# A change to a kernel

A Trainium2 kernel in Tile for eight cores. Each change is traced through the code before it is run; then its result is given, and at the end why.

## The inputs

From the reference program:

~~~python
kernel_name = 'mk_xattn_seq_d2_seqx_r4_f3fdea'
~~~

The reference program's inputs, by name, type and shape, before any split over the cores:

~~~text
x: bfloat16 [16, 256, 256]
ctx_1024: bfloat16 [16, 77, 256]
L0_xattn_sa_norm_w: bfloat16 [256]
L0_xattn_sa_wq: bfloat16 [256, 256]
L0_xattn_sa_wk: bfloat16 [256, 256]
L0_xattn_sa_wv: bfloat16 [256, 256]
L0_xattn_sa_wo: bfloat16 [256, 256]
L0_xattn_ca_norm_w: bfloat16 [256]
L0_xattn_ca_wq: bfloat16 [256, 256]
L0_xattn_ca_wk: bfloat16 [256, 256]
L0_xattn_ca_wv: bfloat16 [256, 256]
L0_xattn_ca_wo: bfloat16 [256, 256]
L0_xattn_mlp_norm_w: bfloat16 [256]
L0_xattn_w_gate: bfloat16 [256, 1024]
L0_xattn_w_up: bfloat16 [256, 1024]
L0_xattn_w_down: bfloat16 [1024, 256]
L1_xattn_norm1_w: bfloat16 [256]
L1_xattn_norm1_b: bfloat16 [256]
L1_xattn_norm2_w: bfloat16 [256]
L1_xattn_norm2_b: bfloat16 [256]
L1_xattn_norm3_w: bfloat16 [256]
L1_xattn_norm3_b: bfloat16 [256]
L1_xattn_gamma1: bfloat16 [256]
L1_xattn_gamma2: bfloat16 [256]
L1_xattn_fc1_w: bfloat16 [4, 256]
L1_xattn_fc1_b: bfloat16 [4]
L1_xattn_fc2_w: bfloat16 [256, 4]
L1_xattn_fc2_b: bfloat16 [256]
~~~

## The kernel

This version passes the check below.

~~~python
from concourse import mybir
from concourse.masks import make_identity
from concourse.libnrt import PhysicalAddress
from concourse.replica_groups import get_dma_mask_from_physical, logical_to_physical_core_id
F32 = mybir.dt.float32
F16 = mybir.dt.float16
BF16 = mybir.dt.bfloat16
AF = mybir.ActivationFunctionType
OP = mybir.AluOpType
AX = mybir.AxisListType
NK = 77
KP = 80
SHIFT = 45.0
DEN_LO, DEN_HI = 1e-30, 1e33
def input_shard_spec():
    ax = ("core_a", "core_b", "hbm")
    return {"x": (ax, None, None), "ctx_1024": (ax, None, None)}
def kernel(tc, ins, outs):
    nc = tc.nc
    out = outs[0]
    PE, V, A, G, SP = nc.tensor, nc.vector, nc.scalar, nc.gpsimd, nc.sync
    L0, L1 = "L0_xattn_", "L1_xattn_"
    with (
        tc.tile_pool(name="const", bufs=1) as cp,
        tc.tile_pool(name="work", bufs=1) as wp,
        tc.tile_pool(name="pt", bufs=5) as ptp,
        tc.psum_pool(name="ps_s", bufs=2) as ps_s,
        tc.psum_pool(name="ps_m", bufs=2) as ps_m,
        tc.psum_pool(name="ps_o", bufs=2) as ps_o,
    ):
        every = [cp.tile([128, 8, 256], BF16, name=f"every{k}") for k in range(4)]
        with tc.collective(replica_groups=[list(range(8))], shared_outs=[e[:] for e in every], sems=4) as cc:
            with tc.block(name="main", schedule_with_timeline_sim=True):
                A.preload_act_table_set("natural_log_exp_and_others")
                x_sb = cp.tile([128, 2, 2, 256], BF16, name="x_sb")
                def bcast(name, parts):
                    t = cp.tile([parts, 256], BF16, name="bc_" + name)
                    SP.dma_start(out=t[:], in_=ins[name][:].partition_broadcast(parts))
                    return t
                def wload(name, k=2):
                    n = ins[name].shape[1]
                    t = cp.tile([128, k, n], BF16, name="w_" + name)
                    SP.dma_start(out=t[:], in_=ins[name][:, :].rearrange("(c p) n -> p c n", p=128))
                    return t
                for b in range(2):
                    SP.dma_start(out=x_sb[:, b], in_=ins["x"][b].rearrange("(t p) d -> p t d", p=128))
                sa_w = bcast(L0 + "sa_norm_w", 128)
                wq = wload(L0 + "sa_wq")
                wk = wload(L0 + "sa_wk")
                wv = wload(L0 + "sa_wv")
                ctx_sb = cp.tile([NK, 2, 256], BF16, name="ctx_sb")
                SP.dma_start(out=ctx_sb[:], in_=ins["ctx_1024"][:, :, :].rearrange("b k d -> k b d"))
                wk2 = wload(L0 + "ca_wk")
                wv2 = wload(L0 + "ca_wv")
                wo = wload(L0 + "sa_wo")
                ca_w = bcast(L0 + "ca_norm_w", 128)
                wq2 = wload(L0 + "ca_wq")
                wo2 = wload(L0 + "ca_wo")
                mlp_w = bcast(L0 + "mlp_norm_w", 128)
                wg = wload(L0 + "w_gate")
                wu = wload(L0 + "w_up")
                wd = wload(L0 + "w_down", k=8)
                n1w = bcast(L1 + "norm1_w", NK)
                n1b = bcast(L1 + "norm1_b", NK)
                rows = cp.tile([16, 256], BF16, name="rows")
                G.memset(rows[:], 0.0)
                SP.dma_start(out=rows[0:4, :], in_=ins[L1 + "fc1_w"][:, :])
                for i, n in enumerate(["norm2_w", "norm2_b", "norm3_w", "norm3_b", "gamma1", "gamma2", "fc2_b"]):
                    SP.dma_start(out=rows[4 + i:5 + i, :], in_=ins[L1 + n][:].unsqueeze(0))
                fc2 = cp.tile([128, 2, 4], BF16, name="fc2")
                SP.dma_start(out=fc2[:], in_=ins[L1 + "fc2_w"][:, :].rearrange("(c p) k -> p c k", p=128))
                b1 = cp.tile([128, 4], BF16, name="b1")
                SP.dma_start(out=b1[:], in_=ins[L1 + "fc1_b"][:].partition_broadcast(128))
                n2w = bcast(L1 + "norm2_w", 128)
                mhalf = cp.tile([128, 2], F32, name="mhalf")
                V.memset(mhalf[:], -0.5)
                eps6 = cp.tile([128, 1], F32, name="eps6")
                V.memset(eps6[:], 1e-6)
                nshift = cp.tile([128, 1], F32, name="nshift")
                V.memset(nshift[:], -SHIFT)
                idf = cp.tile([128, 128], F32, name="idf")
                make_identity(nc, idf[:])
                idh = cp.tile([128, 128], F16, name="idh")
                V.tensor_copy(out=idh[:], in_=idf[:])
                idb = cp.tile([128, 128], BF16, name="idb")
                V.tensor_copy(out=idb[:], in_=idf[:])
                mask = cp.tile([128, 2], F32, name="mask")
                V.tensor_reduce(out=mask[:], in_=idf[:].rearrange("q (g p d) -> q p g d", p=2, d=16),
                                axis=AX.XY, op=OP.add)
                sel4 = cp.tile([128, 4], F32, name="sel4")
                V.tensor_reduce(out=sel4[:], in_=idf[:].rearrange("q (g j) -> q j g", j=32)[:, 0:4, :],
                                axis=AX.X, op=OP.add)
                sel = cp.tile([128, 4, 128], BF16, name="sel")
                G.tensor_scalar(out=sel[:], in0=sel4[:].unsqueeze(2).to_broadcast([128, 4, 128]),
                                scalar1=-1.0, scalar2=None, op0=OP.mult)
                ones_m = cp.tile([128, 128], F32, name="ones_m")
                G.memset(ones_m[:], 1.0 / 256.0)
                ones_c = cp.tile([128, 1], F32, name="ones_c")
                G.memset(ones_c[:], 1.0)
                ones_b = cp.tile([128, 1], BF16, name="ones_b")
                G.memset(ones_b[:], 1.0)
                ones_r = cp.tile([1, 128], F16, name="ones_r")
                G.memset(ones_r[:], 1.0)
                mqz = [[cp.tile([128, 2, 4, 32], BF16, name=f"mqz{b}")] for b in range(2)]
                vaz = [cp.tile([128, 2, 16, 17], F16, name=f"vaz{b}") for b in range(2)]
                for b in range(2):
                    G.memset(mqz[b][0][:], 0.0)
                    G.memset(vaz[b][:, :, :, 16:17], 1.0)
                def rsqrt_eps(dst, src, eps, scale=1.0):
                    P = dst.shape[0]
                    V.tensor_scalar(out=dst, in0=src, scalar1=scale, scalar2=eps, op0=OP.mult, op1=OP.add)
                    G.tensor_tensor(out=dst, in0=dst, in1=mhalf[0:P, :], op=OP.pow)
                def transpose_to(dst, srcs, idn, dt):
                    pt = ps_m.tile([128, 2, 256], dt, name="tp", tag="mm")
                    for c in range(2):
                        for t in range(2):
                            PE.transpose(pt[:, c, t * 128:(t + 1) * 128], srcs(c, t), idn[:])
                    V.tensor_copy(out=dst, in_=pt[:])
                def rmsnorm_T(b, src, wb, nm):
                    sq = wp.tile([128, 2, 256], F32, name="sq", tag=f"sq{b}")
                    ss = wp.tile([128, 2], F32, name="ss", tag=f"ss{b}")
                    rs = wp.tile([128, 2], F32, name="rs", tag=f"rs{b}")
                    hn = wp.tile([128, 2, 256], F16, name="hn", tag=f"hn{b}")
                    hT = wp.tile([128, 2, 256], F16, name="hT" + nm, tag=f"hT{nm}{b}")
                    pt = ps_m.tile([128, 2, 2, 128], F16, name="tp", tag="mm")
                    for t in range(2):
                        if t == 0:
                            A.activation(out=sq[:, 0], in_=src[:, 0], func=AF.Square, accum_out=ss[:, 0:1])
                        else:
                            V.scalar_tensor_tensor(out=sq[:, 1], in0=src[:, 1], scalar=1.0, in1=src[:, 1], op0=OP.mult,
                                                   op1=OP.mult, accum_out=ss[:, 1:2])
                        A.activation(out=rs[:, t:t + 1], in_=ss[:, t:t + 1], func=AF.Ln, scale=1.0 / 256.0, bias=eps6[:])
                        A.activation(out=rs[:, t:t + 1], in_=rs[:, t:t + 1], func=AF.Exp, scale=-0.5)
                    for t in range(2):
                        V.scalar_tensor_tensor(out=hn[:, t], in0=src[:, t], scalar=rs[:, t:t + 1], in1=wb[:],
                                               op0=OP.mult, op1=OP.mult)
                        for c in range(2):
                            PE.transpose(pt[:, t, c], hn[:, t, c * 128:(c + 1) * 128], idh[:])
                        (V.tensor_copy if t else A.copy)(out=hT[:].rearrange("d c (t q) -> d t c q", t=2)[:, t], in_=pt[:, t])
                    return hT
                def projT(w, hT, n):
                    p = ps_m.tile([128, 2, n], F32, name="pj", tag="mm")
                    for c in range(2):
                        for kc in range(2):
                            PE.matmul(p[:, c], lhsT=w[:, kc, c * 128:(c + 1) * 128], rhs=hT[:, kc],
                                      start=(kc == 0), stop=(kc == 1))
                    return p
                def masked(dst, p):
                    V.tensor_scalar(out=dst[:, 0], in0=p[:], scalar1=mask[:, 0:1], scalar2=None, op0=OP.mult)
                    A.activation(out=dst[:, 1], in_=p[:], func=AF.Copy, scale=mask[:, 1:2])
                def mT_from(b, mq):
                    pm = ps_m.tile([128, 256], BF16, name="pmT", tag="mm")
                    for t in range(2):
                        PE.transpose(pm[:, t * 128:(t + 1) * 128], mq[:, t].rearrange("q g j -> q (g j)"), idb[:])
                    mT = wp.tile([128, 256], BF16, name="mT", tag=f"mT{b}")
                    V.tensor_copy(out=mT[:], in_=pm[:])
                    return mT
                rall = cp.tile([128, 72], F32, name="rall")
                rsa = rall[:, 0:64].rearrange("q (b c t h) -> q b c t h", b=2, c=2, t=2)
                okm = cp.tile([128, 72], F32, name="okm")
                oks = cp.tile([128, 2], F32, name="oks")
                okn = cp.tile([1, 1], mybir.dt.int32, name="okn")
                LATE = 68
                def in_range(cols, dst):
                    V.tensor_scalar(out=okm[:, cols], in0=rall[:, cols], scalar1=1.0 / DEN_HI, scalar2=None, op0=OP.is_ge)
                    V.scalar_tensor_tensor(out=okm[:, cols], in0=rall[:, cols], scalar=1.0 / DEN_LO, in1=okm[:, cols],
                                           op0=OP.is_le, op1=OP.mult, accum_out=dst)
                def guard():
                    in_range(slice(0, LATE), oks[:, 0:1])
                    with tc.high_priority(offset=60):
                        in_range(slice(LATE, 72), oks[:, 1:2])
                        pc = ps_o.tile([1, 1], F32, name="pok", tag="po")
                        for i in range(2):
                            PE.matmul(pc[:], lhsT=oks[:, i:i + 1], rhs=ones_c[:], start=(i == 0), stop=(i == 1))
                        V.tensor_copy(out=okn[:], in_=pc[:])
                def norm_half(b, po, c, on, oT, r=None):
                    if r is None:
                        r = wp.tile([128, 2, 8], F32, name="rden", tag=f"rden{b}")
                    V.reciprocal(out=r[:], in_=po[:, :, :, 16])
                    pt = ps_o.tile([128, 2, 128], F16, name="tpo", tag="po")
                    for t in range(2):
                        V.tensor_tensor(out=on[:, t, c * 128:(c + 1) * 128].rearrange("q (h d) -> q h d", d=16),
                                        in0=po[:, t, :, 0:16], in1=r[:, t].unsqueeze(2).to_broadcast([128, 8, 16]), op=OP.mult)
                        PE.transpose(pt[:, t], on[:, t, c * 128:(c + 1) * 128], idh[:])
                    if c == 0:
                        V.tensor_copy(out=oT[:, c], in_=pt[:].rearrange("d t q -> d (t q)"))
                    else:
                        A.copy(out=oT[:, c, 0:128], in_=pt[:, 0])
                        V.tensor_copy(out=oT[:, c, 128:256], in_=pt[:, 1])
                def out_proj(b, oT, w_o, resid, hname):
                    p = ps_m.tile([128, 2, 256], F32, name="pwo", tag="mm")
                    h = wp.tile([128, 2, 256], F32, name=hname, tag=f"{hname}{b}")
                    for t in range(2):
                        for c in range(2):
                            PE.matmul(p[:, t], lhsT=oT[:, c, t * 128:(t + 1) * 128], rhs=w_o[:, c],
                                      start=(c == 0), stop=(c == 1))
                    for t in range(2):
                        V.tensor_tensor(out=h[:, t], in0=p[:, t], in1=resid[:, t], op=OP.add)
                    return h
                v4 = "p c (b k) -> p c b k"
                cT = cp.tile([128, 2, 2 * KP], BF16, name="cT")
                k2m = cp.tile([128, 2, 2, 2 * KP], F16, name="k2m")
                v2 = cp.tile([NK, 2, 16, 17], F16, name="v2")
                st = cp.tile([NK, 2, 6], F32, name="st1")
                mv = cp.tile([NK, 2, 2], F32, name="mv1")
                rs1 = cp.tile([NK, 2], F32, name="rs1")
                xn = cp.tile([NK, 2, 256], F32, name="xn")
                xl = cp.tile([NK, 2, 256], F16, name="xl")
                XT = cp.tile([128, 2, 2 * KP], F16, name="XT")
                XwT = cp.tile([128, 2, 2 * KP], F16, name="XwT")
                col = cp.tile([128, 2, 16], F32, name="col")
                colh = cp.tile([128, 2, 16], BF16, name="colh")
                kb = cp.tile([1, 2 * KP], F16, name="kb")
                Y = cp.tile([NK, 2, 5], F16, name="Y")
                kbc = cp.tile([NK, 2], F32, name="kbc")
                W2T = cp.tile([128, 2, 5], F32, name="W2T")
                W2c = cp.tile([128, 2, 5], F32, name="W2c")
                MT = cp.tile([128, 2, 6], F32, name="MT")
                A6 = cp.tile([6, 6], F16, name="A6")
                pr2 = cp.tile([128, 2, 5, 5], F32, name="pr2")
                gram = cp.tile([128, 5, 5], F32, name="gram")
                RT = cp.tile([128, 2, 11], F32, name="RT")
                R5 = cp.tile([5, 256], F16, name="R5")
                R6 = cp.tile([6, 256], F16, name="R6")
                def prep1():
                    V.memset(cT[:], 0.0)
                    pt = ps_m.tile([128, 2, 2 * KP], BF16, name="pct", tag="mm")
                    for c in range(2):
                        for b in range(2):
                            PE.transpose(pt[:, c, b * KP:b * KP + NK], ctx_sb[:, b, c * 128:(c + 1) * 128],
                                         idb[0:NK, 0:NK])
                    V.tensor_copy(out=cT[:].rearrange(v4, b=2)[:, :, :, 0:NK], in_=pt[:].rearrange(v4, b=2)[:, :, :, 0:NK])
                    masked(k2m, projT(wk2, cT, 2 * KP))
                    G.memset(v2[:, :, :, 16:17], 1.0)
                    p = ps_m.tile([NK, 2, 256], F32, name="pv2", tag="mm")
                    for b in range(2):
                        for kc in range(2):
                            PE.matmul(p[:, b], lhsT=cT[:, kc, b * KP:b * KP + NK], rhs=wv2[:, kc],
                                      start=(kc == 0), stop=(kc == 1))
                    V.tensor_copy(out=v2[:, :, :, 0:16], in_=p[:].rearrange("k b (h d) -> k b h d", d=16))
                    yield
                def prep2():
                    for b in range(2):
                        V.bn_stats(out=st[:, b], in_=ctx_sb[:, b])
                        V.bn_aggr(out=mv[:, b], in_=st[:, b])
                    rsqrt_eps(rs1[:], mv[:, :, 1], 1e-5)
                    for b in range(2):
                        V.tensor_scalar(out=xn[:, b], in0=ctx_sb[:, b], scalar1=mv[:, b, 0:1], scalar2=rs1[:, b:b + 1],
                                        op0=OP.subtract, op1=OP.mult)
                        G.tensor_tensor(out=xn[:, b], in0=xn[:, b], in1=n1w[:], op=OP.mult)
                        G.tensor_tensor(out=xl[:, b], in0=xn[:, b], in1=n1b[:], op=OP.add)
                    V.memset(XT[:], 0.0)
                    pt = ps_m.tile([128, 2, 2 * KP], F16, name="pxt", tag="mm")
                    for c in range(2):
                        for b in range(2):
                            PE.transpose(pt[:, c, b * KP:b * KP + NK], xl[:, b, c * 128:(c + 1) * 128], idh[0:NK, 0:NK])
                    V.tensor_copy(out=XT[:].rearrange(v4, b=2)[:, :, :, 0:NK], in_=pt[:].rearrange(v4, b=2)[:, :, :, 0:NK])
                    yield
                    pr = ps_m.tile([128, 2, 16], BF16, name="prow", tag="mm")
                    for c in range(2):
                        PE.transpose(pr[:, c], rows[:, c * 128:(c + 1) * 128], idb[0:16, 0:16])
                    V.tensor_copy(out=col[:], in_=pr[:])
                    V.tensor_copy(out=colh[:], in_=pr[:])
                    for c in range(2):
                        V.tensor_scalar(out=XwT[:, c], in0=XT[:, c], scalar1=col[:, c, 4:5], scalar2=None, op0=OP.mult)
                    pk = ps_m.tile([1, 2 * KP], F32, name="pkb", tag="mm")
                    for c in range(2):
                        PE.matmul(pk[:], lhsT=colh[:, c, 5:6], rhs=XT[:, c], start=(c == 0), stop=(c == 1))
                    V.tensor_copy(out=kb[:], in_=pk[:])
                    py = ps_m.tile([NK, 2, 6], F32, name="py", tag="mm")
                    for b in range(2):
                        for c in range(2):
                            PE.matmul(py[:, b], lhsT=XT[:, c, b * KP:b * KP + NK], rhs=colh[:, c, 0:6],
                                      start=(c == 0), stop=(c == 1))
                    G.memset(Y[:, :, 4:5], 1.0)
                    V.tensor_tensor(out=Y[:, :, 0:4], in0=py[:, :, 0:4], in1=b1[0:NK].unsqueeze(1).to_broadcast([NK, 2, 4]),
                                    op=OP.add)
                    V.tensor_scalar(out=kbc[:], in0=py[:, :, 5], scalar1=1.0 / 16.0, scalar2=None, op0=OP.mult)
                    yield
                    V.tensor_copy(out=W2T[:, :, 0:4], in_=fc2[:])
                    V.tensor_copy(out=W2T[:, :, 4:5], in_=col[:, :, 10:11])
                    pw = ps_m.tile([128, 5], F32, name="pw", tag="mm")
                    for c in range(2):
                        PE.matmul(pw[:], lhsT=ones_m[:], rhs=W2T[:, c], start=(c == 0), stop=(c == 1))
                    for c in range(2):
                        V.tensor_tensor(out=W2c[:, c], in0=W2T[:, c], in1=pw[:], op=OP.subtract)
                    V.tensor_tensor(out=MT[:, :, 0:5], in0=W2c[:], in1=col[:, :, 6:7].to_broadcast([128, 2, 5]), op=OP.mult)
                    V.tensor_copy(out=MT[:, :, 5:6], in_=col[:, :, 7:8])
                    pa = ps_m.tile([6, 6], F32, name="pa", tag="mm")
                    for c in range(2):
                        PE.matmul(pa[:], lhsT=MT[:, c], rhs=MT[:, c], start=(c == 0), stop=(c == 1))
                    V.tensor_scalar(out=A6[:], in0=pa[:], scalar1=1.0 / 16.0, scalar2=None, op0=OP.mult)
                    for c in range(2):
                        V.tensor_tensor(out=pr2[:, c], in0=W2c[:, c].unsqueeze(2).to_broadcast([128, 5, 5]),
                                        in1=W2c[:, c].unsqueeze(1).to_broadcast([128, 5, 5]), op=OP.mult)
                    yield
                    pg = ps_m.tile([128, 25], F32, name="pg", tag="mm")
                    for c in range(2):
                        PE.matmul(pg[:], lhsT=ones_m[:], rhs=pr2[:, c].rearrange("p a b -> p (a b)"),
                                  start=(c == 0), stop=(c == 1))
                    V.tensor_copy(out=gram[:].rearrange("p a b -> p (a b)"), in_=pg[:])
                    V.tensor_scalar(out=gram[:, 4, 4:5], in0=gram[:, 4, 4:5], scalar1=1e-5, scalar2=None, op0=OP.add)
                    yield
                    V.tensor_tensor(out=RT[:, :, 0:5], in0=W2T[:], in1=col[:, :, 9:10].to_broadcast([128, 2, 5]), op=OP.mult)
                    V.tensor_tensor(out=RT[:, :, 4:5], in0=RT[:, :, 4:5], in1=col[:, :, 5:6], op=OP.add)
                    V.tensor_tensor(out=RT[:, :, 5:11], in0=MT[:], in1=col[:, :, 8:9].to_broadcast([128, 2, 6]), op=OP.mult)
                    V.tensor_tensor(out=RT[:, :, 5:11], in0=RT[:, :, 5:11], in1=col[:, :, 9:10].to_broadcast([128, 2, 6]),
                                    op=OP.mult)
                    for (lo, hi, dst) in ((0, 5, R5), (5, 11, R6)):
                        prt = ps_m.tile([hi - lo, 256], F32, name="prt", tag="mm")
                        for c in range(2):
                            PE.transpose(prt[:, c * 128:(c + 1) * 128], RT[:, c, lo:hi], idf[:])
                        V.tensor_copy(out=dst[:], in_=prt[:])
                    yield
                mine = [cp.tile([128, 512], BF16, name=f"mine{b}") for b in range(2)]
                def self_attn(b, res, use_max=False):
                    hT = rmsnorm_T(b, x_sb[:, b], sa_w, "a")
                    yield
                    qT = wp.tile([128, 2, 256], F16, name="qT", tag=f"qT{b}")
                    km = wp.tile([128, 2, 2, 256], F16, name="km", tag=f"km{b}")
                    va = vaz[b]
                    def qk(c):
                        pqk = ps_m.tile([128, 2, 256], F32, name="pqk", tag="mm")
                        for i, w in enumerate((wq, wk)):
                            for kc in range(2):
                                PE.matmul(pqk[:, i], lhsT=w[:, kc, c * 128:(c + 1) * 128], rhs=hT[:, kc],
                                          start=(kc == 0), stop=(kc == 1))
                        V.tensor_copy(out=qT[:, c], in_=pqk[:, 0])
                        V.tensor_scalar(out=km[:, 0, c], in0=pqk[:, 1], scalar1=mask[:, 0:1], scalar2=None, op0=OP.mult)
                        if c == 0:
                            A.activation(out=km[:, 1, c], in_=pqk[:, 1], func=AF.Copy, scale=mask[:, 1:2])
                        else:
                            V.tensor_scalar(out=km[:, 1, c], in0=pqk[:, 1], scalar1=mask[:, 1:2], scalar2=None, op0=OP.mult)
                    def value():
                        pv = ps_m.tile([128, 2, 256], F32, name="pv", tag="mm")
                        for t in range(2):
                            for kc in range(2):
                                PE.matmul(pv[:, t], lhsT=hT[:, kc, t * 128:(t + 1) * 128], rhs=wv[:, kc],
                                          start=(kc == 0), stop=(kc == 1))
                        V.tensor_copy(out=va[:, :, :, 0:16], in_=pv[:].rearrange("k t (h d) -> k t h d", d=16))
                    qk(0)
                    yield
                    mT = None
                    if use_max:
                        qk(1)
                        mq = mqz[b][0]
                        for t in range(2):
                            for c in range(2):
                                for r in range(2):
                                    s = ps_s.tile([128, 2, 2, 256], F32, name="s", tag="s")
                                    for g in range(2):
                                        rw = slice((2 * r + g) * 32, (2 * r + g) * 32 + 32)
                                        PE.matmul(s[:, g], lhsT=qT[rw, c, t * 128:(t + 1) * 128],
                                                  rhs=km[rw, :, c, :], start=True, stop=True)
                                    V.tensor_reduce(out=mq[:, t, 2 * r:2 * r + 2, 2 * c:2 * c + 2], in_=s[:],
                                                    axis=AX.X, op=OP.max)
                        mT = mT_from(b, mq)
                    yield
                    on = wp.tile([128, 2, 256], F16, name="on", tag=f"on{b}")
                    oT = wp.tile([128, 2, 256], F16, name="oT", tag=f"oT{b}")
                    for c in range(2):
                        po = ps_o.tile([128, 2, 8, 17], F32, name="po", tag="po")
                        for r in range(2):
                            for par in range(2):
                                s = ps_s.tile([128, 2, 2, 256], F32, name="s", tag="s")
                                for kt in range(2):
                                    for g in range(2):
                                        rw = slice((2 * r + g) * 32, (2 * r + g) * 32 + 32)
                                        PE.matmul(s[:, g, kt], lhsT=km[rw, par, c, kt * 128:(kt + 1) * 128],
                                                  rhs=qT[rw, c], start=True, stop=mT is None)
                                        if mT is not None:
                                            PE.matmul(s[:, g, kt], lhsT=sel[rw, 2 * c + par, :], rhs=mT[rw, :],
                                                      start=False, stop=True)
                                P = ptp.tile([128, 2, 2, 256], BF16, name="P", tag="P")
                                A.activation(out=P[:], in_=s[:], func=AF.Exp, scale=0.25,
                                             bias=(nshift[:] if mT is None else 0.0))
                                first = c == 0 and r == 0 and par == 0
                                if first:
                                    yield
                                    value()
                                    if not use_max:
                                        qk(1)
                                yield
                                for g in range(2):
                                    hl = 2 * (2 * r + g) + par
                                    for t in range(2):
                                        for kt in range(2):
                                            PE.matmul(po[:, t, hl], lhsT=P[:, g, kt, t * 128:(t + 1) * 128],
                                                      rhs=va[:, kt, 8 * c + hl], start=(kt == 0), stop=(kt == 1))
                        norm_half(b, po, c, on, oT, None if use_max else rsa[:, b, c])
                    res["h1"] = out_proj(b, oT, wo, x_sb[:, b], "h1")
                    yield
                def cross_attn(b, h1, res):
                    hT = rmsnorm_T(b, h1, ca_w, "b")
                    yield
                    qT = wp.tile([128, 2, 256], F16, name="qT2", tag=f"qT2{b}")
                    pq = projT(wq2, hT, 256)
                    V.tensor_copy(out=qT[:], in_=pq[:])
                    ks = slice(b * KP, b * KP + NK)
                    mq = mqz[b][0]
                    for t in range(2):
                        for r in range(2):
                            s = ps_s.tile([128, 2, 512], F32, name="s", tag="s")
                            sv = s[:, :, 0:4 * NK].rearrange("q g (j k) -> q g j k", k=NK)
                            for c in range(2):
                                for g in range(2):
                                    rw = slice((2 * r + g) * 32, (2 * r + g) * 32 + 32)
                                    PE.matmul(sv[:, g, 2 * c:2 * c + 2], lhsT=qT[rw, c, t * 128:(t + 1) * 128],
                                              rhs=k2m[rw, :, c, ks], start=True, stop=True)
                            V.tensor_reduce(out=mq[:, t, 2 * r:2 * r + 2, 0:4], in_=sv, axis=AX.X, op=OP.max)
                        yield
                    mT = mT_from(b, mq)
                    yield
                    on = wp.tile([128, 2, 256], F16, name="on", tag=f"on{b}")
                    oT = wp.tile([128, 2, 256], F16, name="oT", tag=f"oT{b}")
                    for c in range(2):
                        po = ps_o.tile([128, 2, 8, 17], F32, name="po", tag="po")
                        for r in range(2):
                            s = ps_s.tile([128, 2, 2, 256], F32, name="s", tag="s")
                            for par in range(2):
                                for g in range(2):
                                    rw = slice((2 * r + g) * 32, (2 * r + g) * 32 + 32)
                                    PE.matmul(s[0:NK, g, par], lhsT=k2m[rw, par, c, ks], rhs=qT[rw, c],
                                              start=True, stop=False)
                                    PE.matmul(s[0:NK, g, par], lhsT=sel[rw, 2 * c + par, 0:NK], rhs=mT[rw, :],
                                              start=False, stop=True)
                            P = ptp.tile([128, 2, 2, 256], BF16, name="P", tag="P")
                            A.activation(out=P[0:NK], in_=s[0:NK], func=AF.Exp, scale=0.25)
                            yield
                            for par in range(2):
                                for g in range(2):
                                    hl = 2 * (2 * r + g) + par
                                    for t in range(2):
                                        PE.matmul(po[:, t, hl], lhsT=P[0:NK, g, par, t * 128:(t + 1) * 128],
                                                  rhs=v2[:, b, 8 * c + hl], start=True, stop=True)
                        norm_half(b, po, c, on, oT)
                    res["h2"] = out_proj(b, oT, wo2, h1[:], "h2")
                    yield
                def mlp(b, h2, res):
                    hT = rmsnorm_T(b, h2, mlp_w, "c")
                    yield
                    aT = wp.tile([128, 8, 256], BF16, name="aT", tag=f"aT{b}")
                    for i in range(4):
                        s = ps_s.tile([128, 2, 2, 256], F32, name="s", tag="s")
                        for w, wt in enumerate((wg, wu)):
                            for j in range(2):
                                ch = 2 * i + j
                                for kc in range(2):
                                    PE.matmul(s[:, w, j], lhsT=wt[:, kc, ch * 128:(ch + 1) * 128], rhs=hT[:, kc],
                                              start=(kc == 0), stop=(kc == 1))
                        t = ptp.tile([128, 2, 256], F32, name="tg", tag="tg")
                        A.activation(out=t[:], in_=s[:, 0], func=AF.Silu)
                        V.tensor_tensor(out=aT[:, 2 * i:2 * i + 2], in0=t[:], in1=s[:, 1], op=OP.mult)
                        yield
                    p = ps_m.tile([128, 2, 256], F32, name="pd", tag="mm")
                    for t in range(2):
                        for ch in range(8):
                            PE.matmul(p[:, t], lhsT=aT[:, ch, t * 128:(t + 1) * 128], rhs=wd[:, ch],
                                      start=(ch == 0), stop=(ch == 7))
                    h3 = wp.tile([128, 2, 256], F32, name="h3", tag=f"h3{b}")
                    V.tensor_tensor(out=h3[:], in0=p[:], in1=h2[:], op=OP.add)
                    res["h3"] = h3
                    yield
                def layer1(b, h3, res, use_max=False):
                    ks = slice(b * KP, b * KP + NK)
                    st = wp.tile([128, 2, 6], F32, name="st", tag=f"st{b}")
                    mv = wp.tile([128, 2, 2], F32, name="mv", tag=f"mv{b}")
                    rs = wp.tile([128, 2], F32, name="rsl", tag=f"rsl{b}")
                    for t in range(2):
                        V.bn_stats(out=st[:, t], in_=h3[:, t])
                        V.bn_aggr(out=mv[:, t], in_=st[:, t])
                    rsqrt_eps(rs[:], mv[:, :, 1], 1e-5)
                    fn = wp.tile([128, 2, 256], F16, name="fn", tag=f"fn{b}")
                    fw = wp.tile([128, 2, 256], F32, name="fw", tag=f"fw{b}")
                    for t in range(2):
                        V.tensor_scalar(out=fn[:, t], in0=h3[:, t], scalar1=mv[:, t, 0:1], scalar2=rs[:, t:t + 1],
                                        op0=OP.subtract, op1=OP.mult)
                        G.tensor_tensor(out=fw[:, t], in0=fn[:, t], in1=n2w[:], op=OP.mult)
                    fT = wp.tile([128, 2, 256], F16, name="fT", tag=f"fT{b}")
                    transpose_to(fT[:], lambda c, t: fn[:, t, c * 128:(c + 1) * 128], idh, F16)
                    yield
                    P1T = wp.tile([NK, 256], BF16, name="P1T", tag=f"P1T{b}")
                    if use_max:
                        ps = ps_m.tile([128, 2, NK], F32, name="ps1", tag="mm")
                        for t in range(2):
                            for c in range(2):
                                PE.matmul(ps[:, t], lhsT=fT[:, c, t * 128:(t + 1) * 128], rhs=XwT[:, c, ks],
                                          start=(c == 0), stop=False)
                            PE.matmul(ps[:, t], lhsT=ones_r[:], rhs=kb[:, ks], start=False, stop=True)
                        m = wp.tile([128, 2], F32, name="m1", tag=f"m1{b}")
                        V.tensor_reduce(out=m[:], in_=ps[:], axis=AX.X, op=OP.max)
                        V.tensor_scalar(out=m[:], in0=m[:], scalar1=-1.0 / 16.0, scalar2=None, op0=OP.mult)
                        P1 = wp.tile([128, 2, NK], F16, name="P1", tag=f"P1{b}")
                        for t in range(2):
                            A.activation(out=P1[:, t], in_=ps[:, t], func=AF.Exp, bias=m[:, t:t + 1], scale=1.0 / 16.0)
                        pt = ps_m.tile([NK, 256], F16, name="p1t", tag="mm")
                        for t in range(2):
                            PE.transpose(pt[:, t * 128:(t + 1) * 128], P1[:, t], idh[:])
                        V.tensor_copy(out=P1T[:], in_=pt[:])
                    else:
                        ps = ps_m.tile([NK, 256], F32, name="ps1", tag="mm")
                        for c in range(2):
                            PE.matmul(ps[:], lhsT=XwT[:, c, ks], rhs=fT[:, c], start=(c == 0), stop=(c == 1))
                        A.activation(out=P1T[:], in_=ps[:], func=AF.Exp, bias=kbc[:, b:b + 1], scale=1.0 / 16.0)
                    yield
                    pz = ps_m.tile([128, 2, 5], F32, name="pz", tag="mm")
                    for t in range(2):
                        PE.matmul(pz[:, t], lhsT=P1T[:, t * 128:(t + 1) * 128], rhs=Y[:, b], start=True, stop=True)
                    rx = wp.tile([128, 4], F32, name="rx", tag=f"rx{b}")
                    ra = rx[:, 0:2] if use_max else rall[:, 64 + 2 * b:66 + 2 * b]
                    rb = rx[:, 2:4] if use_max else rall[:, 68 + 2 * b:70 + 2 * b]
                    V.reciprocal(out=ra, in_=pz[:, :, 4])
                    g5 = wp.tile([128, 2, 5], F32, name="g5", tag=f"g5{b}")
                    G.memset(g5[:, :, 4:5], 1.0)
                    for t in range(2):
                        A.activation(out=g5[:, t, 0:4], in_=pz[:, t, 0:4], func=AF.Gelu, scale=ra[:, t:t + 1])
                    yield
                    o25 = wp.tile([128, 2, 5, 5], F32, name="o25", tag=f"o25{b}")
                    var = wp.tile([128, 2], F32, name="var", tag=f"var{b}")
                    V.tensor_tensor(out=o25[:], in0=g5[:].unsqueeze(3).to_broadcast([128, 2, 5, 5]),
                                    in1=g5[:].unsqueeze(2).to_broadcast([128, 2, 5, 5]), op=OP.mult)
                    V.tensor_tensor(out=o25[:], in0=o25[:], in1=gram[:].unsqueeze(1).to_broadcast([128, 2, 5, 5]), op=OP.mult)
                    V.tensor_reduce(out=var[:], in_=o25[:], axis=AX.XY, op=OP.add)
                    G.tensor_tensor(out=var[:], in0=var[:], in1=mhalf[:], op=OP.pow)
                    yield
                    n6 = wp.tile([128, 2, 6], F16, name="n6", tag=f"n6{b}")
                    G.memset(n6[:, :, 5:6], 1.0)
                    V.tensor_tensor(out=n6[:, :, 0:5], in0=g5[:], in1=var[:].unsqueeze(2).to_broadcast([128, 2, 5]),
                                    op=OP.mult)
                    pn = ps_m.tile([6, 256], F16, name="pn", tag="mm")
                    for t in range(2):
                        PE.transpose(pn[:, t * 128:(t + 1) * 128], n6[:, t], idh[:])
                    nT = wp.tile([6, 256], F16, name="nT", tag=f"nT{b}")
                    V.tensor_copy(out=nT[:], in_=pn[:])
                    yield
                    pan = ps_m.tile([6, 256], F32, name="pan", tag="mm")
                    PE.matmul(pan[:], lhsT=A6[:], rhs=nT[:], start=True, stop=True)
                    AnT = wp.tile([6, 256], F16, name="AnT", tag=f"AnT{b}")
                    V.tensor_copy(out=AnT[:], in_=pan[:])
                    yield
                    p2 = ps_s.tile([128, 2, 256], F32, name="p2", tag="s")
                    for t in range(2):
                        PE.matmul(p2[:, t], lhsT=AnT[:, t * 128:(t + 1) * 128], rhs=nT[:], start=True, stop=True)
                    P2T = wp.tile([128, 2, 256], BF16, name="P2T", tag=f"P2T{b}")
                    if use_max:
                        m2 = wp.tile([128, 2], F32, name="m2", tag=f"m2{b}")
                        V.tensor_reduce(out=m2[:], in_=p2[:], axis=AX.X, op=OP.max, negate=True)
                        P2 = wp.tile([128, 2, 256], F16, name="P2", tag=f"P2{b}")
                        for t in range(2):
                            A.activation(out=P2[:, t], in_=p2[:, t], func=AF.Exp, bias=m2[:, t:t + 1])
                        transpose_to(P2T[:], lambda c, t: P2[:, t, c * 128:(c + 1) * 128], idh, F16)
                    else:
                        A.activation(out=P2T[:], in_=p2[:], func=AF.Exp)
                    yield
                    pg5 = ps_m.tile([5, 256], F32, name="pg5", tag="mm")
                    for t in range(2):
                        PE.transpose(pg5[:, t * 128:(t + 1) * 128], g5[:, t], idf[:])
                    g5T = wp.tile([5, 256], F16, name="g5T", tag=f"g5T{b}")
                    V.tensor_copy(out=g5T[:], in_=pg5[:])
                    pfa = ps_m.tile([128, 2, 256], F32, name="pfa", tag="mm")
                    for t in range(2):
                        PE.matmul(pfa[:, t], lhsT=g5T[:, t * 128:(t + 1) * 128], rhs=R5[:], start=True, stop=True)
                    V.tensor_tensor(out=fw[:], in0=pfa[:], in1=fw[:], op=OP.add)
                    yield
                    pd2 = ps_m.tile([128, 2], F32, name="pd2", tag="mm")
                    for t in range(2):
                        for kt in range(2):
                            PE.matmul(pd2[:, t:t + 1], lhsT=P2T[:, kt, t * 128:(t + 1) * 128], rhs=ones_b[:],
                                      start=(kt == 0), stop=(kt == 1))
                    V.reciprocal(out=rb, in_=pd2[:])
                    psa = ps_o.tile([6, 256], F32, name="psa", tag="po")
                    for kt in range(2):
                        PE.matmul(psa[:], lhsT=n6[:, kt], rhs=P2T[:, kt], start=(kt == 0), stop=(kt == 1))
                    aT6 = wp.tile([6, 256], BF16, name="aT6", tag=f"aT6{b}")
                    V.tensor_copy(out=aT6[:], in_=psa[:])
                    yield
                    pf = ps_m.tile([128, 2, 256], F32, name="pf", tag="mm")
                    for t in range(2):
                        PE.matmul(pf[:, t], lhsT=aT6[:, t * 128:(t + 1) * 128], rhs=R6[:], start=True, stop=True)
                        V.scalar_tensor_tensor(out=mine[b][:, t * 256:(t + 1) * 256], in0=pf[:, t], scalar=rb[:, t:t + 1],
                                               in1=fw[:, t], op0=OP.mult, op1=OP.add)
                def chain(b, use_max=False):
                    res = {}
                    yield from self_attn(b, res, use_max)
                    yield from cross_attn(b, res["h1"], res)
                    yield from mlp(b, res["h2"], res)
                    yield from layer1(b, res["h3"], res, use_max)
                def extras():
                    for _ in range(6):
                        yield
                    yield from prep1()
                    yield from prep2()
                live = [(chain(0), 0), (chain(1), 0), (extras(), -100)]
                while live:
                    for g in list(live):
                        if g[1]:
                            with tc.high_priority(offset=g[1]):
                                done = next(g[0], "end") == "end"
                        else:
                            done = next(g[0], "end") == "end"
                        if done:
                            live.remove(g)
                guard()
            okv = nc.values_load(okn[:], min_val=0, max_val=9216)
            with tc.If(okv < 9216):
                live = [chain(0, True), chain(1, True)]
                while live:
                    for g in list(live):
                        if next(g, "end") == "end":
                            live.remove(g)
            E = mybir.EngineType
            ov = out[:, :, :].rearrange("(r b) (t p) d -> b p r t d", b=2, p=128)
            for arm in tc.SwitchCoreId([E.Pool, E.SP, E.Activation], n=512):
                node, rank = arm.node_id_4, arm.logical % 8
                root = logical_to_physical_core_id(arm.logical - rank, node)
                if rank:
                    at = PhysicalAddress.from_phys(root, node_id=node)
                    engines = get_dma_mask_from_physical(int(arm) % 128, root)
                    for k in range(4):
                        cc.remote_dma(every[k][:, rank], mine[k // 2][:, k % 2 * 256:k % 2 * 256 + 256],
                                      remote_sem=cc.sems[k], pid=at.pnc, routing_id=at.rid, dma_engine_mask=engines)
                else:
                    cc.wait_entry_barrier(synchronizes=[])
                    peers = [logical_to_physical_core_id(arm.logical + r, node) for r in range(1, 8)]
                    inc = sum(get_dma_mask_from_physical(p, root).bit_count() for p in peers)
                    for b in range(2):
                        (A if b else SP).dma_start(out=ov[b][:, 0], in_=mine[b][:].rearrange("p (t d) -> p t d", t=2))
                    for k in range(4):
                        cc.wait_inc(cc.sems[k], inc, acquire=[every[k][:]])
                        (A if k % 2 else SP).dma_start(out=ov[k // 2][:, 1:8, k % 2], in_=every[k][:, 1:8])
~~~

## The check

Each version is built for the chip and then run in the instruction-level simulator with its race detector on. The run must end, and the outputs must be finite and agree with the reference within bounds. A version can fail by a data race, a semaphore race, a deadlock, NaN or inf, wrong values, a read of memory that it has not written, or a refusal by the build. The simulator fills memory that was never written with NaN and refuses most reads of bytes that still belong to an earlier tile. Tile gives a tile its slot at its first write; tiles of one tag take their slots in the order in which the code first writes them, while other ready work may be reordered; a deadlock over slots is found when the kernel is built.

## Change 1, to the kernel above

~~~diff
--- before.py
+++ after.py
@@ -93,6 +93,14 @@
                 sel = cp.tile([128, 4, 128], BF16, name="sel")
                 G.tensor_scalar(out=sel[:], in0=sel4[:].unsqueeze(2).to_broadcast([128, 4, 128]),
                                 scalar1=-1.0, scalar2=None, op0=OP.mult)
+                id64 = cp.tile([128, 128], BF16, name="id64")
+                G.tensor_scalar(out=id64[:], in0=idf[:], scalar1=1.0 / 64.0, scalar2=None, op0=OP.mult)
+                krow = cp.tile([128, 2], F32, name="krow")
+                V.tensor_reduce(out=krow[:], in_=idf[:].rearrange("q (g p d) -> q p g d", p=2, d=16)[:, ::-1, :, 0:1],
+                                axis=AX.XY, op=OP.add)
+                V.tensor_scalar(out=krow[:], in0=krow[:], scalar1=-64.0, scalar2=None, op0=OP.mult)
+                wq2z = cp.tile([128, 2, 2, 256], BF16, name="wq2z")
+                mqc = [cp.tile([128, 2, 2, 256], BF16, name=f"mqc{b}") for b in range(2)]
                 ones_m = cp.tile([128, 128], F32, name="ones_m")
                 G.memset(ones_m[:], 1.0 / 256.0)
                 ones_c = cp.tile([128, 1], F32, name="ones_c")
@@ -105,6 +113,7 @@
                 vaz = [cp.tile([128, 2, 16, 17], F16, name=f"vaz{b}") for b in range(2)]
                 for b in range(2):
                     G.memset(mqz[b][0][:], 0.0)
+                    G.memset(mqc[b][:], 0.0)
                     G.memset(vaz[b][:, :, :, 16:17], 1.0)
                 def rsqrt_eps(dst, src, eps, scale=1.0):
                     P = dst.shape[0]
@@ -200,6 +209,7 @@
                 v4 = "p c (b k) -> p c b k"
                 cT = cp.tile([128, 2, 2 * KP], BF16, name="cT")
                 k2m = cp.tile([128, 2, 2, 2 * KP], F16, name="k2m")
+                k2z = cp.tile([128, 2, 2, 2 * KP], F16, name="k2z")
                 v2 = cp.tile([NK, 2, 16, 17], F16, name="v2")
                 st = cp.tile([NK, 2, 6], F32, name="st1")
                 mv = cp.tile([NK, 2, 2], F32, name="mv1")
@@ -231,6 +241,12 @@
                                          idb[0:NK, 0:NK])
                     V.tensor_copy(out=cT[:].rearrange(v4, b=2)[:, :, :, 0:NK], in_=pt[:].rearrange(v4, b=2)[:, :, :, 0:NK])
                     masked(k2m, projT(wk2, cT, 2 * KP))
+                    for par in range(2):
+                        G.tensor_scalar(out=k2z[:, par], in0=k2m[:, par], scalar1=krow[:, par:par + 1], scalar2=None, op0=OP.add)
+                    G.memset(wq2z[:], 0.0)
+                    for par in range(2):
+                        G.tensor_copy(out=wq2z[:, par].rearrange("i k (h p d) -> i k h p d", p=2, d=16)[:, :, :, par],
+                                      in_=wq2[:].rearrange("i k (h p d) -> i k h p d", p=2, d=16)[:, :, :, par])
                     G.memset(v2[:, :, :, 16:17], 1.0)
                     p = ps_m.tile([NK, 2, 256], F32, name="pv2", tag="mm")
                     for b in range(2):
@@ -397,22 +413,33 @@
                     pq = projT(wq2, hT, 256)
                     V.tensor_copy(out=qT[:], in_=pq[:])
                     ks = slice(b * KP, b * KP + NK)
-                    mq = mqz[b][0]
-                    for t in range(2):
-                        for r in range(2):
+                    mq = mqc[b]
+                    qz = wp.tile([128, 2, 2, 256], F16, name="qz", tag=f"qz{b}")
+                    on = wp.tile([128, 2, 256], F16, name="on", tag=f"on{b}")
+                    oT = wp.tile([128, 2, 256], F16, name="oT", tag=f"oT{b}")
+                    def qmax(c):
+                        for t in range(2):
                             s = ps_s.tile([128, 2, 512], F32, name="s", tag="s")
                             sv = s[:, :, 0:4 * NK].rearrange("q g (j k) -> q g j k", k=NK)
-                            for c in range(2):
+                            for r in range(2):
                                 for g in range(2):
                                     rw = slice((2 * r + g) * 32, (2 * r + g) * 32 + 32)
-                                    PE.matmul(sv[:, g, 2 * c:2 * c + 2], lhsT=qT[rw, c, t * 128:(t + 1) * 128],
+                                    PE.matmul(sv[:, g, 2 * r:2 * r + 2], lhsT=qT[rw, c, t * 128:(t + 1) * 128],
                                               rhs=k2m[rw, :, c, ks], start=True, stop=True)
-                            V.tensor_reduce(out=mq[:, t, 2 * r:2 * r + 2, 0:4], in_=sv, axis=AX.X, op=OP.max)
-                        yield
-                    mT = mT_from(b, mq)
-                    yield
-                    on = wp.tile([128, 2, 256], F16, name="on", tag=f"on{b}")
-                    oT = wp.tile([128, 2, 256], F16, name="oT", tag=f"oT{b}")
+                            mo = mq[:, t, c, 16:240].rearrange("q (p x) -> q p x", p=2)[:, :, 0:97:32]
+                            V.tensor_reduce(out=mo.rearrange("q p (r g) -> q g r p", g=2),
+                                            in_=sv.rearrange("q g (r p) k -> q g r p k", p=2), axis=AX.X, op=OP.max)
+                        pz = ps_m.tile([128, 2, 256], F32, name="pz2", tag="mm")
+                        for par in range(2):
+                            for kc in range(2):
+                                PE.matmul(pz[:, par], lhsT=wq2z[:, par, kc, c * 128:(c + 1) * 128], rhs=hT[:, kc],
+                                          start=(kc == 0), stop=False)
+                            for t in range(2):
+                                PE.matmul(pz[:, par, t * 128:(t + 1) * 128], lhsT=mq[:, t, c, par * 128:(par + 1) * 128],
+                                          rhs=id64[:], start=False, stop=True)
+                        A.copy(out=qz[:, c], in_=pz[:])
+                    qmax(0)
+                    yield
                     for c in range(2):
                         po = ps_o.tile([128, 2, 8, 17], F32, name="po", tag="po")
                         for r in range(2):
@@ -420,12 +447,13 @@
                             for par in range(2):
                                 for g in range(2):
                                     rw = slice((2 * r + g) * 32, (2 * r + g) * 32 + 32)
-                                    PE.matmul(s[0:NK, g, par], lhsT=k2m[rw, par, c, ks], rhs=qT[rw, c],
-                                              start=True, stop=False)
-                                    PE.matmul(s[0:NK, g, par], lhsT=sel[rw, 2 * c + par, 0:NK], rhs=mT[rw, :],
-                                              start=False, stop=True)
+                                    PE.matmul(s[0:NK, g, par], lhsT=k2z[rw, par, c, ks], rhs=qz[rw, c, par],
+                                              start=True, stop=True)
                             P = ptp.tile([128, 2, 2, 256], BF16, name="P", tag="P")
                             A.activation(out=P[0:NK], in_=s[0:NK], func=AF.Exp, scale=0.25)
+                            if c == 0 and r == 0:
+                                yield
+                                qmax(1)
                             yield
                             for par in range(2):
                                 for g in range(2):
~~~

### Trace

1. Hunks in order.
- Hunk 1 adds `id64` (BF16, 128x128), `krow` (F32, 128x2), `wq2z` (BF16, 2 KiB a partition) and `mqc[0..1]` (BF16, 2 KiB each).
- Hunk 2 zeroes `mqc`.
- Hunk 3 adds `k2z` (F16, 1280 bytes).
- Hunk 4, in `prep1`, fills `k2z` from `k2m` and `krow`, and `wq2z` from `wq2`.
- Hunk 5 replaces the max pass of `cross_attn` by `qmax(c)`: tag "s" tiles now hold both r for one c, the maxima go to `mqc`, and `pz2` (tag "mm") is copied to `qz`.
- Hunk 6 replaces the pair of score matmuls by one over `k2z` and `qz`, and calls `qmax(1)` after the first exp.

2. Is `krow` the right selector? `idf` is viewed as q p g d, with p reversed and only d = 0 kept. Hence `krow[q, p]` is 1 where q % 16 == 0 and q's half is 1-p, then times -64. For p=0 the rows are 16, 48, 80, 112; for p=1 they are 0, 32, 64, 96. `k2m[:, par]` is zero in the other half by `masked`, so `k2z[:, par]` holds the masked keys plus one row of -64 in each group of 32. The negative step `::-1` is an AP slice whose builder support is not printed; the skill allows a step of -1 on VectorE. It stays a small refusal risk.

3. Does `mo` hit those rows? `16:240` has 224 elements, two runs of 112 starting at 16 and 128. `0:97:32` gives 16, 48, 80, 112 and 128, 160, 192, 224. Relative to `par * 128` these are 16, 48, 80, 112 for par 0 and 0, 32, 64, 96 for par 1, exactly step 2's rows. The four entries are split as (r g), so index 2r+g is the row strip 2r+g of `rw`. The input index j = 2r+p matches `sv[:, g, 2 * r:2 * r + 2]`, whose pair is the par dimension of `k2m[rw, :, c, ks]`. Indices agree.

4. Is the reduce legal in dimensions? The input has free dims g (step 512), r (154), p (77) and k (1), four; r and p merge as well, since 154 = 2*77. The output has g, r, p, three. The ISA's tensor layout is 4-D, so no certain refusal is seen here.

5. Is the arithmetic equal? `wq2z` keeps only columns of half par, so `pz[:, par]` is q masked to that half. The `id64` matmul adds `mq[q, row]/64` at the selected rows. The product with -64 is minus the max, as the `sel` matmul gave before. BF16 max divided by 64 is a power-of-two scaling and fits F16. Unselected `mqc` bytes are zero by `G.memset(mqc[b][:], 0.0)`. Values agree.

6. Does accumulation in `pz` hold? It is 2*256*4 = 2048 bytes, one bank. For par 0: start over columns 0-255, kc=1 adds, then the two halves follow. Only afterwards does par 1's start clear the bank's bits, with group 0 finished; the skill's PSUM page says the clear leaves data. All these matmuls contract over 128 rows, so one row tile writes the bank. As to the bank's bits and the row tile, closed.

7. Are new names written before read? `prep1` runs in round 7 of the first live loop, after six bare yields. `self_attn` yields three times before its loop and ten or so more, so `cross_attn` is traced after `k2z`, `wq2z` and `k2m` are written. `wq2` comes from its DMA. `qz[:, 0]` is written by `qmax(0)`; `qz[:, 1]` by `qmax(1)`, traced before the c=1 loop. Every first read follows its writer.

8. Could slots lock? Tag "s" has two slots. The first attention `s` is released by its exp; `qmax(1)` then takes two, each released by its reduce, then `pz2`, released by `A.copy`. `po` is first written only after the next yield. PSUM stays 4+2+2 banks. No cycle appears. SBUF growth is about 12 to 13 KiB in a kernel well below the limit.

9. What does the new loop in `qmax` do to banks? `s` is `[128, 2, 512]` F32, so index g selects one bank. For t=0, c=0 the matmuls are:
- r=0, g=0: rows 0-31 into bank g0, columns 0-153.
- r=0, g=1: rows 32-63 into bank g1, columns 0-153.
- r=1, g=0: rows 64-95 into bank g0, columns 154-307.
- r=1, g=1: rows 96-127 into bank g1, columns 154-307.
In the removed code one `s` belonged to one r, and the inner loop was over c: bank g received only row strip 2r+g, twice.

10. Can the first and third matmul overlap? Each contracts over 32 partitions at a different start, so their row tiles differ, and both write all 128 output partitions of one bank. They are separated only by a matmul to another row tile, which itself runs concurrently. The Trainium skill, TensorE page, says matmuls in distinct row groups run concurrently, starting about 4 ns apart; 154 columns take about 64 ns. Its PSUM page says different row tiles may not access one bank at the same time, that software must order them, and that two such writes raise the collision error at four or more columns. Does Tile order them? Two TensorE instructions in one tile get queue order only, which does not suffice across row tiles. Queue order keeps the starts in sequence, not the writes apart.

11. Is there any wait between them? The only consumer in the loop is `V.tensor_reduce`, placed after all four matmuls. Disjoint columns do not help, since the rule is by bank and quadrant. The same pair recurs in bank g1 and for every t, c and b. The suspicion is not closed by any line.

12. Do the score matmuls share the fault? `s[0:NK, g, par]` takes rows 2r+g for both par, one row tile a bank, with r selecting a new `s`. That place is sound.

13. Weighing: layout, arithmetic, initialization and slots agree. The fault met first is the bank conflict of row tiles g and g+2 in `qmax(0)`, present on every run. A refusal over `::-1` or the reduce's dimensions is less likely. A pass remains possible if the detector treats TensorE's writes as ordered by its queue. The forecast is a data race through a PSUM bank conflict.

Verdict before the run: it fails with a data race (chance of passing: 30 in 100).

### Result

The version failed with a data race.

~~~text
concourse.bass_interp.WorkerRaceCondition: Worker process crashed during simulation: 1 (exit code 1), 2 (exit code 1), 3 (exit code 1), 4 (exit code 1), 5 (exit code 1), 6 (exit code 1), 7 (exit code 1), 8 (exit code 1)
Worker 1 raised bass_rust.PsumBankConflict: PSUM bank conflict (core 0): PE WRITE(s_780) and the earlier PE WRITE(s_780) both use PSUM bank 0, partitions 0-31, and nothing orders them: the earlier instruction is PE instruction #568 and engine PE is only synchronized with PE instructions through #562. PSUM collision: two Tensor Engine matmuls from different row tiles (stationary operands at SBUF partitions 0 and 64, tiling mode 32x128) write the same PSUM bank quadrant (partitions 0-127 and 0-127) without ordering. The PE array runs different row tiles of one tiling mode concurrently; on trn2 t [cut]
Prior Instruction I-781 :  PE Matmult out=[dt.float32@s_780_set:[[1024, 128], [1, 154]]] in=[dt.float16@k2m_226_set:[[640, 32], [320, 2], [1, 77]], dt.float16@qT2_770_set:[[512, 32], [1, 128]]] start_tensor_calc=True stop_tensor_calc=True tile_size=(32, 128) tile_position=(0, 0) ldweights=False  layer=timed_kernel
Current Instruction I-783 :  PE Matmult out=[dt.float32@s_780_set+154:[[1024, 128], [1, 154]]] in=[dt.float16@k2m_226_set+40960:[[640, 32], [320, 2], [1, 77]], dt.float16@qT2_770_set+32768:[[512, 32], [1, 128]]] start_tensor_calc=True stop_tensor_calc=True tile_size=(32, 128) tile_position=(64, 0) ldweights=False  layer=timed_kernel
Prior Instruction Traceback:
File "kernel.py", line 628, in kernel
done = next(g[0], "end") == "end"
File "kernel.py", line 613, in chain
yield from cross_attn(b, res["h1"], res)
File "kernel.py", line 441, in cross_attn
qmax(0)
File "kernel.py", line 427, in qmax
~~~

## Why change 1 failed

Another version passed the same check. Against the failing version:

~~~diff
--- before.py
+++ after.py
@@ -418,25 +418,27 @@
                     on = wp.tile([128, 2, 256], F16, name="on", tag=f"on{b}")
                     oT = wp.tile([128, 2, 256], F16, name="oT", tag=f"oT{b}")
                     def qmax(c):
-                        for t in range(2):
+                        for r in range(2):
                             s = ps_s.tile([128, 2, 512], F32, name="s", tag="s")
                             sv = s[:, :, 0:4 * NK].rearrange("q g (j k) -> q g j k", k=NK)
-                            for r in range(2):
+                            for t in range(2):
                                 for g in range(2):
                                     rw = slice((2 * r + g) * 32, (2 * r + g) * 32 + 32)
-                                    PE.matmul(sv[:, g, 2 * r:2 * r + 2], lhsT=qT[rw, c, t * 128:(t + 1) * 128],
+                                    PE.matmul(sv[:, g, 2 * t:2 * t + 2], lhsT=qT[rw, c, t * 128:(t + 1) * 128],
                                               rhs=k2m[rw, :, c, ks], start=True, stop=True)
-                            mo = mq[:, t, c, 16:240].rearrange("q (p x) -> q p x", p=2)[:, :, 0:97:32]
-                            V.tensor_reduce(out=mo.rearrange("q p (r g) -> q g r p", g=2),
-                                            in_=sv.rearrange("q g (r p) k -> q g r p k", p=2), axis=AX.X, op=OP.max)
+                            mo = mq[:, :, c, 16:240].rearrange("q t (p x) -> q t p x", p=2)[:, :, :, 64 * r:64 * r + 33:32]
+                            V.tensor_reduce(out=mo.rearrange("q t p g -> q g t p"),
+                                            in_=sv.rearrange("q g (t p) k -> q g t p k", p=2), axis=AX.X, op=OP.max)
                         pz = ps_m.tile([128, 2, 256], F32, name="pz2", tag="mm")
                         for par in range(2):
                             for kc in range(2):
                                 PE.matmul(pz[:, par], lhsT=wq2z[:, par, kc, c * 128:(c + 1) * 128], rhs=hT[:, kc],
-                                          start=(kc == 0), stop=False)
-                            for t in range(2):
-                                PE.matmul(pz[:, par, t * 128:(t + 1) * 128], lhsT=mq[:, t, c, par * 128:(par + 1) * 128],
-                                          rhs=id64[:], start=False, stop=True)
+                                          start=(kc == 0), stop=(kc == 1))
+                                if kc == 0:
+                                    for t in range(2):
+                                        PE.matmul(pz[:, par, t * 128:(t + 1) * 128],
+                                                  lhsT=mq[:, t, c, par * 128:(par + 1) * 128], rhs=id64[:],
+                                                  start=False, stop=False)
                         A.copy(out=qz[:, c], in_=pz[:])
                     qmax(0)
                     yield
~~~

In `qmax`, `for r in range(2):` ran inside a single `s` tile. Bank g of `s` therefore received row strip 2r+g for both r. For g=0 these are rows 0-31 (columns 0-153) and rows 64-95 (columns 154-307).

The message names this pair: I-781 at `tile_position=(0, 0)` and I-783 at `tile_position=(64, 0)`. I-783's output is offset by 154, and both write bank 0 across all 128 partitions. The only consumer, `V.tensor_reduce`, comes after all four matmuls. PE was known to be synchronized only through #562, while the earlier write is #568.

The rule is in the message and on the skill's PSUM page: different row tiles may not write one bank at the same time, and software must order them. Disjoint columns do not help.

The original kernel had the same kind of 32-row matmuls, protected by one `s` per r, so each bank saw one row strip.

The repair puts `for r in range(2):` around the `s` allocation and `for t in range(2):` inside. Bank g then receives strip 2r+g twice, from the same row tile. That cures the fault. The moved `id64` matmuls have no part in it.

A chip would be expected to raise the collision error: the skill page measured error 1004 at four or more columns per matmul, and these write 154 (this kernel not run on one).

The trace in hindsight. The forecast was right, by the right cause; steps 9 to 11 decided it, and the message repeats their bank, row strips and 154-column offset.

At least two side steps are false. Step 2: "the skill allows a step of -1 on VectorE"; after the rearrange, p steps 16 elements, so `::-1` steps -16, and the skill's ±1 is only a condition of a performance mode. Step 8: "about 12 to 13 KiB"; the additions are 256+8+2048+4096+1280+4096 = 11784 bytes, about 11.5 KiB.

The run reached simulation, so the build accepted `::-1` and the four-dimensional reduce, step 4's doubt. Step 13's doubt that queue order might satisfy the detector is settled too. Values past the conflict were not run in this version.

To carry over. When a loop over 32-row operand slices is moved inside one PSUM tile, list for each bank the row strips that write it before the next consumer. Two different strips of one tiling mode that write the same PSUM bank quadrant without an ordering wait or an explicit drain between them conflict, even at disjoint columns.
